# A change to a kernel

A Trainium2 kernel in raw Bass. Each change is traced through the code before it is run; then its result is given, and at the end why.

## The inputs

The reference program's inputs, by name, type and shape:

~~~text
L0_attn_x: float32 [2, 512, 256]
L0_attn_Wq: float32 [3, 256, 256]
L0_attn_Wk: float32 [3, 256, 256]
L0_attn_Wv: float32 [3, 256, 256]
L0_attn_fc_w: float32 [256, 256]
L0_attn_fc_b: float32 [256]
L0_ffn_W_up: float32 [1024, 256]
L0_ffn_W_gate: float32 [1024, 256]
L0_ffn_W_down: float32 [256, 1024]
L1_attn_W_Q: float32 [16, 256, 128]
L1_attn_W_K: float32 [16, 256, 128]
L1_attn_W_V: float32 [16, 256, 128]
L1_attn_W_O: float32 [16, 128, 256]
L1_attn_b_Q: float32 [16, 128]
L1_attn_b_K: float32 [16, 128]
L1_attn_b_V: float32 [16, 128]
L1_attn_b_O: float32 [256]
L1_ffn_weight: float32 [256, 256]
L1_ffn_bias: float32 [256]
~~~

## The kernel

This version passes the check below. Parts that the changes do not touch are left out, as marked.

~~~python
from contextlib import ExitStack
import concourse.bass as bass
from concourse import mybir
F32 = mybir.dt.float32
F32R = mybir.dt.float32r
BF16 = mybir.dt.bfloat16
ALU = mybir.AluOpType
ACT = mybir.ActivationFunctionType
AX = mybir.AxisListType
RADD = bass.bass_isa.ReduceOp.add
P = 128
D = 256
KD = D // P
HALVES = 2
SEQ = 512
CT = SEQ // P
TILES = HALVES * CT
EPS = 1e-5
H0 = 3
DE = 1024
ECH = DE // P
FFN_STEPS = HALVES * ECH
H1 = 16
DH = 128
PAIRS = H1 // 2
WINDOWS = 2 * H1
QSCALE = float(1.0 / (DH ** 0.5))
MASKED = -1e30
W_COLS = KD * 2 * DH
PACK = 4 * W_COLS + 6
QMAX = 127.0
QMIN = -128.0
ROUND = 1.5 * 2.0 ** 23
def build(nc, x, wq0, wk0, wv0, fcT, fcb, wupT, wgateT, wdownT, pack1, bo1, qw, qb, out):
    ctx = ExitStack()
    with ctx:
        def sb(name, shape, dt=F32, where=ctx):
            return where.enter_context(nc.sbuf_tensor(name, shape, dt))
        def sem(name):
            return ctx.enter_context(nc.semaphore(name))
        X = sb("X", [P, TILES, D])
        XN = sb("XN", [P, CT, D])
# ... lines 43 to 75 left out
        bv = sb("bv", [P, 2])
# ... lines 77 to 102 left out
        SIL = sb("SIL", [P, 3, SEQ])
        HID = sb("HID", [P, 3, SEQ])
# ... lines 105 to 110 left out
        V_hi = sb("V_hi", [P, TILES, 2 * DH], F32R)
        V_lo = sb("V_lo", [P, TILES, 2 * DH], F32R)
        PR = sb("PR", [P, CT, SEQ])
        PT_hi = sb("PT_hi", [P, CT, SEQ], F32R)
        PT_lo = sb("PT_lo", [P, CT, SEQ], F32R)
        Z_hi = sb("Z_hi", [P, 2, SEQ], F32R)
        Z_lo = sb("Z_lo", [P, 2, SEQ], F32R)
# ... lines 118 to 126 left out
        XQT = sb("XQT", [P, TILES, KD, P], BF16)
        OUT = sb("OUT", [P, TILES, D])
        bank = [ctx.enter_context(nc.psum_tensor(f"bank{i}", [P, 512], F32)) for i in range(8)]
# ... lines 130 to 133 left out
        ld_pack = sem("ld_pack")
        st_out = sem("st_out")
        pool_step, consts, masks = sem("pool_step"), sem("consts"), sem("masks")
        ln_stats, ln_aggr, ln_var = sem("ln_stats"), sem("ln_aggr"), sem("ln_var")
# ... lines 138 to 148 left out
        hid_hi, hid_lo, down_done = sem("hid_hi"), sem("hid_lo"), sem("down_done")
        wa_hi, wa_dve, wa_pool = sem("wa_hi"), sem("wa_dve"), sem("wa_pool")
        wb_dve, wb_pool, bv_ready = sem("wb_dve"), sem("wb_pool"), sem("bv_ready")
        pj_psum, pj_hi, pj_lo = sem("pj_psum"), sem("pj_hi"), sem("pj_lo")
        s_psum, s_max, s_exp, s_rec, p_norm = (sem(n) for n in ("s_psum", "s_max", "s_exp", "s_rec", "p_norm"))
        t_psum, pt_hi, t_free = sem("t_psum"), sem("pt_hi"), sem("t_free")
        z_psum, z_hi, z_free = sem("z_psum"), sem("z_hi"), sem("z_free")
        o_psum, o_free = sem("o_psum"), sem("o_free")
        q_absmax, q_scale, q_inv, q_clip, q_round = (
            sem(n) for n in ("q_absmax", "q_scale", "q_inv", "q_clip", "q_round"))
        q_ready, qt_psum, qt_done, y_psum = (sem(n) for n in ("q_ready", "qt_psum", "qt_done", "y_psum"))
        y_scaled, y_weighted = sem("y_scaled"), sem("y_weighted")
        y_product, y_done = sem("y_product"), sem("y_done")
        block = ctx.enter_context(nc.Block())
        EVEN = [("T", 0), ("T", 1), ("W", 2), ("O", 0), ("S", 0), ("T", 2), ("T", 3), ("S", 1), ("Q", 0), ("S", 2),
                ("O", 1), ("A", 0), ("K", 1), ("S", 3), ("V", 2)]
        ODD = [("T", 0), ("T", 1), ("W", 2), ("S", 0), ("Q", 0), ("T", 2), ("T", 3), ("S", 1), ("S", 2), ("K", 1),
               ("A", 0), ("S", 3), ("V", 2)]
        ODD_SPLITS = [("T", 0), ("T", 1), ("W", 2), ("S", 0), ("T", 2), ("T", 3), ("S", 1), ("Q", 0), ("S", 2),
                      ("K", 1), ("A", 0), ("S", 3)]
        def window_work(ww, first=False, last=False, splits=False):
            order = (EVEN, ODD_SPLITS if splits else ODD)[ww % 2]
            if last and ww == 2:
                order = [item for item in order if item[0] != "A"] + ([] if splits else [("A", 0)])
            if last and ww == 3 and splits:
                order = order[:2] + [("B", 0)] + order[2:]
            for kind, c in order:
                if first and kind == "O":
                    continue
                if last and ((ww >= 2 and kind in "QKV") or (ww == 3 and kind in "SW")):
                    continue
                yield kind, c
        LN_BANKS = {0: (0, 1), 1: (6, 7), 2: (0, 1), 3: (0, 1), 4: (0, 1), 5: (6, 7)}
        GF_USES = 2 * H0
        def y_use(s, j):
            return GF_USES + (j if s == 0 else 2 + 6 * (s - 1) + CT + j)
        def v_use(s, m):
            return GF_USES + 2 + 6 * s + m
        def pj0_bank(use):
            return bank[3 + use % 3]
        def q_bank(t):
            return bank[3 * (t % 2)][:].bitcast(BF16)
        GROUPS = ((0, CT), (CT, CT + 2), (CT + 2, TILES))
        def out_bank(last, r):
            return bank[5 if last and r == 1 else 7]
        def split_mm(pe, dst, a_hi, a_lo, b_hi, b_lo, first, last, share=False):
            pe.matmul(dst, a_hi, b_hi, start=first, stop=False, skip_group_check=share)
            pe.matmul(dst, a_hi, b_lo, start=False, stop=False, skip_group_check=share)
            return pe.matmul(dst, a_lo, b_hi, start=False, stop=last, skip_group_check=share)
        def half_cols(b, c=0, n=CT):
            return slice(b * SEQ + c * P, b * SEQ + (c + n) * P)
        @block.sync
        def _(sp):
            for h in range(H0):
                sp.dma_start(Wk_sb[:, KD * h:KD * (h + 1), :],
                             wk0[h].rearrange("(k p) e -> p k e", p=P)).then_inc(ld_qk0[h], 16)
                if h == 0:
                    sp.dma_start(X[:, 0:CT, :], x[0].rearrange("(c p) d -> p c d", p=P)).then_inc(ld_x[0], 16)
            sp.dma_start(X[:, CT:TILES, :], x[1].rearrange("(c p) d -> p c d", p=P)).then_inc(ld_x[1], 16)
            sp.dma_start(Wv_sb[:], wv0.rearrange("h (k p) e -> p (h k) e", p=P)).then_inc(ld_v0, 16)
            sp.dma_start(fcT_sb[:], fcT.rearrange("(k p) o -> p k o", p=P)).then_inc(ld_v0, 16)
            for i, w in enumerate((wupT, wgateT)):
                sp.dma_start(wraw[:, i, :].rearrange("p (k e) -> p k e", k=KD),
                             w.rearrange("(k p) e -> p k e", p=P)).then_inc(ld_w[i], 16)
            sp.dma_start(wraw[:, 2, :].rearrange("p (k d) -> p k d", k=ECH),
                         wdownT.rearrange("(k p) d -> p k d", p=P)).then_inc(ld_w[2], 16)
            sp.dma_start(stage[:], pack1[0]).then_inc(ld_pack, 16)
            with sp.Fori(1, PAIRS) as p:
                sp.wait_ge(wb_dve, p)
                sp.wait_ge(wb_pool, p)
                sp.dma_start(stage[:], pack1[p]).then_inc(ld_pack, 16)
            for b in range(HALVES):
                for c in range(CT):
                    t = CT * b + c
                    sp.wait_ge(y_done, t + 1)
                    sp.dma_start(out[b, c * P:(c + 1) * P, :], OUT[:, t, :]).then_inc(st_out, 16)
            sp.wait_ge(st_out, 16 * TILES)
        @block.tensor
        def _(pe):
            def layernorm_turn(k):
                b = k % 2
                b0, b1 = LN_BANKS[k]
                for c in range(CT):
                    pe.wait_ge(ln_norm, CT * k + c + 1)
                    for j, bk in enumerate((b0, b1)):
                        mm = pe.transpose(bank[bk][:, c * P:(c + 1) * P], XN[:, c, j * P:(j + 1) * P], ident[:])
                mm.then_inc(xt_psum, 1)
            pe.wait_ge(consts, 1)
            for g in range(GF_USES):
                h = g % H0
                pe.wait_ge(*((ld_qk0[h], 32) if g < H0 else (ld_v0, 32)))
                if g == 2:
                    layernorm_turn(0)
# ... lines 242 to 244 left out
                for e in range(KD):
                    for d in range(KD):
                        if g < H0:
                            lhs, rhs = Wq_sb[:, KD * h + d, e * P:(e + 1) * P], Wk_sb[:, KD * h + d, :]
                        else:
                            lhs, rhs = Wv_sb[:, KD * h + d, e * P:(e + 1) * P], fcT_sb[:, d, :]
                        mm = pe.matmul(dst[:, e * D:(e + 1) * D], lhs, rhs, start=(d == 0), stop=(d == KD - 1))
# ... lines 252 to 264 left out
            def project_y(s):
                b, h = divmod(s, H0)
                pe.wait_ge(xt_lo, 2 * (b + 1))
                for j in range(KD):
                    use = y_use(s, j)
                    pe.wait_ge(pj0_done, use - 2)
                    for k in range(KD):
                        mm = split_mm(pe, pj0_bank(use)[:], GF_hi[:, h, k, j * P:(j + 1) * P],
                                      GF_lo[:, h, k, j * P:(j + 1) * P], XT_hi[:, k, half_cols(b)],
                                      XT_lo[:, k, half_cols(b)], k == 0, k == KD - 1)
                    mm.then_inc(pj0_psum, 1)
            def scores0(s, m):
                b, h = divmod(s, H0)
                i = CT * s + m
                if i >= 3:
                    pe.wait_ge(s0_exp, i - 2)
                for k in range(KD):
                    mm = split_mm(pe, bank[i % 3][:], XT_hi[:, k, half_cols(b, m, 1)], XT_lo[:, k, half_cols(b, m, 1)],
                                  Y_hi[:, k, :], Y_lo[:, k, :], k == 0, k == KD - 1)
                mm.then_inc(s0_psum, 1)
            def values0(s, m):
                b, h = divmod(s, H0)
                use = v_use(s, m)
                pe.wait_ge(pj0_done, use - 2)
                for k in range(KD):
                    mm = split_mm(pe, pj0_bank(use)[:, 0:D], XT_hi[:, k, half_cols(b, m, 1)],
                                  XT_lo[:, k, half_cols(b, m, 1)], GF_hi[:, H0 + h, k, :], GF_lo[:, H0 + h, k, :],
                                  k == 0, k == KD - 1)
                mm.then_inc(pj0_psum, 1)
# ... lines 294 to 343 left out
            def down(q):
                b, e = divmod(q, ECH)
                pe.wait_ge(hid_lo, q + 1)
                if e == 0:
                    pe.wait_ge(x_added, CT * (HALVES + b))
                for c in range(CT):
                    dst = bank[6 + c // 2][:, (c % 2) * D:(c % 2 + 1) * D]
# ... lines 351 to 364 left out
            def project_qk(w, ww, which):
                b, h = divmod(ww % 4, 2)
                use3 = 3 * ww + which
                first_pair = isinstance(w, int) and w < 2
                if not (first_pair and use3 < 2):
                    pe.wait_ge(pj_lo, 3 * w + which - 1)
                for k in range(KD):
                    cols = slice(h * DH, (h + 1) * DH)
                    mm = split_mm(pe, bank[use3 % 2][:], W_hi[:, which, k, cols], W_lo[:, which, k, cols],
                                  XT_hi[:, k, half_cols(b)], XT_lo[:, k, half_cols(b)], k == 0, k == KD - 1)
                mm.then_inc(pj_psum, 1)
            def project_v(w, ww):
                b, part = divmod(ww % 4, 2)
                use3 = 3 * ww + 2
                pe.wait_ge(pj_lo, 3 * w + 1)
                for i in range(2):
                    c = 2 * part + i
                    for k in range(KD):
                        mm = split_mm(pe, bank[use3 % 2][:, i * 2 * DH:(i + 1) * 2 * DH],
                                      XT_hi[:, k, half_cols(b, c, 1)], XT_lo[:, k, half_cols(b, c, 1)],
                                      W_hi[:, 2, k, :], W_lo[:, 2, k, :], k == 0, k == KD - 1)
                mm.then_inc(pj_psum, 1)
            def scores(w, ww, c):
                slot = ww % 2
                if c == 0:
                    pe.wait_ge(pj_lo, 3 * w + 2)
                if not (isinstance(w, int) and w == 0 and c < 2):
                    pe.wait_ge(s_exp, 4 * w + c - 1)
                n = max((c + 1) * P, 2 * P)
                dst = bank[2 + c % 2]
                cols = slice(c * P, (c + 1) * P)
                pe.matmul(dst[:, 0:n], Q_hi[:, slot, cols], K_hi[:, slot, 0:n], start=True, stop=False)
                m0 = max(c - 1, 0) * P
                pe.matmul(dst[:, m0:m0 + 2 * P], ident_r[:], causal[:, P:3 * P] if c == 0 else causal[:, 0:2 * P],
                          start=False, stop=False, skip_group_check=True)
                pe.matmul(dst[:, 0:n], Q_hi[:, slot, cols], K_lo[:, slot, 0:n], start=False, stop=False)
                pe.matmul(dst[:, 0:n], Q_lo[:, slot, cols], K_hi[:, slot, 0:n], start=False,
                          stop=True).then_inc(s_psum, 1)
            def turn(w, c):
                pe.wait_ge(p_norm, 4 * w + c + 1)
                pe.wait_ge(t_free, 4 * w + c + 1)
                for j in range(c + 1):
                    mm = pe.transpose(bank[4 + c % 2][:, j * P:(j + 1) * P], PR[:, c, j * P:(j + 1) * P], ident[:])
                mm.then_inc(t_psum, 1)
            def attend(w, ww, p):
                b, h = divmod(ww, 2)
                pe.wait_ge(t_free, 4 * w + 6)
                pe.wait_ge(z_free, w + 1)
                if h == 0:
                    pe.wait_ge(pj_lo, 12 * p + 6 * (b + 1))
                for j in range(CT):
                    q0 = min(j * P, SEQ - 2 * P)
                    v = (slice(None), CT * b + j, slice(h * DH, (h + 1) * DH))
                    mm = split_mm(pe, bank[6][:, q0:SEQ], V_hi[v], V_lo[v], PT_hi[:, j, q0:SEQ], PT_lo[:, j, q0:SEQ],
                                  j == 0, j == CT - 1, share=True)
                mm.then_inc(z_psum, 1)
            def project_out(p, b, r, last=False):
                if r == 0:
                    pe.wait_ge(wb_dve, p + 1)
                    pe.wait_ge(wb_pool, p + 1)
                    pe.wait_ge(z_free, 4 * p + 2 * b + 3)
                if not (last and r == 1):
                    pe.wait_ge(o_free, 4 * p + 2 * b + r + 1)
                for i in range(2):
                    cols = slice((2 * r + i) * P, (2 * r + i + 1) * P)
                    for h in range(2):
                        mm = split_mm(pe, out_bank(last, r)[:, i * D:(i + 1) * D], Z_hi[:, h, cols], Z_lo[:, h, cols],
                                      WO_hi[:, h, :], WO_lo[:, h, :], h == 0, h == 1)
                mm.then_inc(o_psum, 1)
            def window(p, ww, first=False, last=False):
                w = 4 * p + ww
                for kind, c in window_work(ww, first, last):
                    if kind == "T":
                        turn(w, c)
                    elif kind == "S":
                        scores(w + 1, ww + 1, c)
                    elif kind == "A":
                        attend(w, ww % 4, p + ww // 4)
                    elif kind == "V":
                        if ww == 2:
                            pe.wait_ge(wa_pool, 2 * p + 4)
                        project_v(w + 2, ww + 2)
                    elif kind == "O":
                        project_out(p, 0 if ww == 2 else 1, c)
                    elif kind in "QK":
                        if ww == 2:
                            pe.wait_ge(wa_dve, 2 * p + 3 + c)
                            if kind == "K":
                                pe.wait_ge(wa_pool, 2 * p + 3)
                        if first and kind == "Q":
                            pe.wait_ge(z_free, 1)
                            pe.wait_ge(o_free, 1)
                        project_qk(w + 2, ww + 2, c)
            def int8_linear(g):
# ... lines 459 to 465 left out
                for t in range(*GROUPS[g]):
                    pe.wait_ge(qt_done, t + 1)
                    if t >= 2:
                        pe.wait_ge(*((y_scaled, t - 1) if t - 2 < CT else (y_product, t - 1 - CT)))
                    for k in range(KD):
                        mm = pe.matmul(bank[1 + t % 2][:, 0:D], XQT[:, t, k, :], wqT[:, k, :],
# ... lines 472 to 500 left out
        def _(act):
# ... lines 502 to 505 left out
            for dst, row in ((fcb_bc, fcb), (bo_bc, bo1), (qb_bc, qb)):
                act.dma_start(dst[:], row.rearrange("(a d) -> a d", a=1).to_broadcast([P, D])).then_inc(ld_bias, 16)
            def layernorm_hi(k):
                b = k % 2
                act.wait_ge(xt_psum, k + 1)
                for j, bk in enumerate(LN_BANKS[k]):
                    act.copy(XT_hi[:, j, half_cols(b)], bank[bk][:]).then_inc(xt_hi, 1)
            for g in range(GF_USES):
                act.wait_ge(pj0_psum, g + 1)
                act.mul(GF_hi[:, g, :, :].rearrange("p k e -> p (k e)"), pj0_bank(g)[:],
                        1.0 / D ** 0.5 if g < H0 else 1.0 / H0).then_inc(pj0_hi, 1)
                if g == 1:
                    layernorm_hi(0)
            def y_hi(s):
                for j in range(KD):
                    use = y_use(s, j)
                    act.wait_ge(pj0_psum, use + 1)
                    act.copy(Y_hi[:, j, :], pj0_bank(use)[:]).then_inc(pj0_hi, 1)
            y_hi(0)
            for s in range(HALVES * H0):
                def exp0(m):
                    i = CT * s + m
                    act.wait_ge(s0_max, i + 1)
                    if s > 0:
                        act.wait_ge(e0_lo, CT * (s - 1) + m + 1)
                    act.activation(E0[:, m, :], bank[i % 3][:], ACT.Exp, bias=nmax0[:, m:m + 1], scale=1.0,
                                   accum_out=sum0[:, m:m + 1]).then_inc(s0_exp, 1)
                def v_hi(m):
                    use = v_use(s, m)
                    act.wait_ge(pj0_psum, use + 1)
                    act.wait_ge(r0, CT * s + m + 1)
                    act.activation(V0_hi[:, m, :], pj0_bank(use)[:, 0:D], ACT.Copy,
                                   scale=rec0[:, m:m + 1]).then_inc(pj0_hi, 1)
                for m in range(CT):
                    exp0(m)
# ... lines 541 to 548 left out
            def silu(q):
                act.wait_ge(up_psum, q + 1)
                if q >= 3:
                    act.wait_ge(prod_done, q - 2)
                act.activation(SIL[:, q % 3, :], bank[2 + q % 2][:], ACT.Silu, scale=tscale[:, 0:1]).then_inc(silu_done, 1)
            def hidden_hi(q):
                act.wait_ge(prod_done, q + 1)
                if q >= 3:
                    act.wait_ge(down_done, q - 2)
                act.copy(HID_hi[:, q % 3, :], HID[:, q % 3, :]).then_inc(hid_hi, 1)
            layernorm_hi(2)
            act.wait_ge(t_step, 2)
            for q in range(FFN_STEPS):
# ... lines 562 to 564 left out
                if q == ECH - 2:
                    layernorm_hi(3)
                if q == FFN_STEPS - 2:
                    layernorm_hi(4)
            hidden_hi(FFN_STEPS - 1)
            def project_hi(w, ww, which):
                b, h = divmod(ww % 4, 2)
                use3 = 3 * ww + which
                act.wait_ge(pj_psum, 3 * w + which + 1)
                src = bank[use3 % 2][:]
                if which == 2:
                    t0 = CT * b + 2 * h
                    ins = act.copy(V_hi[:, t0:t0 + 2, :].rearrange("p t e -> p (t e)"), src)
                else:
                    dst = (Q_hi, K_hi)[which][:, ww % 2, :]
                    ins = act.activation(dst, src, ACT.Identity, bias=bqk[:, 2 * which + h:2 * which + h + 1], scale=1.0)
                ins.then_inc(pj_hi, 1)
            def exp1(w, c):
                act.wait_ge(s_max, 4 * w + c + 1)
                act.activation(PR[:, c, 0:(c + 1) * P], bank[2 + c % 2][:, 0:(c + 1) * P], ACT.Exp,
                               bias=nmax1[:, c:c + 1], scale=1.0, accum_out=sum1[:, c:c + 1]).then_inc(s_exp, 1)
            def probs_hi(w, c):
                act.wait_ge(t_psum, 4 * w + c + 1)
                act.copy(PT_hi[:, 0:c + 1, c * P:(c + 1) * P],
                         bank[4 + c % 2][:, 0:(c + 1) * P].rearrange("p (j q) -> p j q", q=P)).then_inc(pt_hi, 1)
            def z_high(w, h):
                act.wait_ge(z_psum, w + 1)
                act.activation(Z_hi[:, h, :], bank[6][:], ACT.Identity, bias=bv[:, h:h + 1], scale=1.0).then_inc(z_hi, 1)
            act.wait_ge(wa_dve, 2)
            for which in range(3):
                project_hi(0, 0, which)
            exp1(0, 0)
            exp1(0, 1)
            project_hi(1, 1, 0)
            exp1(0, 2)
            project_hi(1, 1, 1)
            exp1(0, 3)
            layernorm_hi(5)
            def window(p, ww, first=False, last=False):
                w = 4 * p + ww
                for kind, c in window_work(ww, first, last, splits=True):
                    if kind == "T":
                        probs_hi(w, c)
                    elif kind == "S":
                        exp1(w + 1, c)
                    elif kind == "A":
                        if ww % 4 == 0:
                            act.wait_ge(bv_ready, p + ww // 4 + 1)
                        z_high(w, ww % 2)
                    elif kind == "B":
                        z_high(w - 1, 0)
                    elif kind in "QK":
                        if ww == 2:
                            act.wait_ge(wa_dve, 2 * p + 3 + c)
                        project_hi(w + 2, ww + 2, c)
                    elif kind == "W":
                        project_hi(w + 1, ww + 1, c)
            def quantised(g):
                act.wait_ge(q_round, g + 1)
                for t in range(*GROUPS[g]):
                    act.activation(XQ_b[:, t, :], XQ2[:, t % CT, :], ACT.Copy, bias=-ROUND, scale=1.0).then_inc(q_ready, 1)
            def int8_turned(g):
                for t in range(*GROUPS[g]):
                    act.wait_ge(qt_psum, t + 1)
                    act.copy(XQT[:, t, :, :].rearrange("p k n -> p (k n)"), q_bank(t)[:, 0:D]).then_inc(qt_done, 1)
            def scale_tokens():
                act.wait_ge(q_scale, 1)
                for t in range(CT):
                    act.wait_ge(y_psum, t + 1)
                    act.activation(OUT[:, t, :], bank[1 + t % 2][:, 0:D], ACT.Copy,
                                   scale=xs[:, t:t + 1]).then_inc(y_scaled, 1)
            window(0, 0, first=True)
            with act.Fori(0, PAIRS - 1) as p:
                for ww in range(1, 5):
                    window(p, ww)
            for ww in range(1, 4):
                window(PAIRS - 1, ww, last=True)
            for g in range(len(GROUPS)):
                quantised(g)
# ... lines 644 to 647 left out
        def _(pool):
# ... lines 649 to 661 left out
            def rstd(k, c0=0, c1=CT):
                pool.wait_ge(ln_var, k + 1 + (c0 > 0))
                pool.tensor_tensor(ln_rs[:, c0:c1], ln_ve[:, c0:c1], neg_half[:, c0:c1], ALU.pow).then_inc(ln_rstd, 1)
            def add_bias(k, bias, c0=0, c1=CT):
                b = k % 2
                pool.wait_ge(ln_norm, CT * k + c1)
                for c in range(c0, c1):
                    t = CT * b + c
                    pool.tensor_tensor(X[:, t, :], X[:, t, :], bias[:], ALU.add).then_inc(x_biased, 1)
            rstd(0)
            pool.wait_ge(ld_bias, 48)
# ... lines 673 to 684 left out
            def split_a(p, i):
                pool.wait_ge(wa_hi, 3 * p + i + 1)
                pool.tensor_tensor(W_lo[:, i, :, :].rearrange("p k e -> p (k e)"),
                                   stage[:, i * W_COLS:(i + 1) * W_COLS],
                                   W_hi[:, i, :, :].rearrange("p k e -> p (k e)"), ALU.subtract).then_inc(wa_pool, 1)
            def split_b(p):
                pool.wait_ge(wb_dve, p + 1)
                pool.tensor_tensor(WO_lo[:].rearrange("p h o -> p (h o)"), stage[:, 3 * W_COLS:4 * W_COLS],
                                   WO_hi[:].rearrange("p h o -> p (h o)"), ALU.subtract).then_inc(wb_pool, 1)
# ... lines 694 to 720 left out
            def window(p, ww, last=False):
                w = 4 * p + ww
                if not (last and ww == 3):
                    normalise(w + 1, 0)
                    if ww == 4:
                        split_b(p + 1)
                    if ww == 1 and not last:
                        split_a(p + 1, 1)
                    normalise(w + 1, 1)
                    if last and ww == 2:
                        rstd(6)
                    if ww == 1 and not last:
                        split_a(p + 1, 2)
            rstd(5)
# ... lines 735 to 738 left out
            window(0, 0)
            with pool.Fori(0, PAIRS - 1) as p:
                for ww in range(1, 5):
                    window(p, ww)
            for ww in range(1, 4):
                window(PAIRS - 1, ww, last=True)
            add_bias(6, qb_bc)
            rstd(7, 0, 2)
            rstd(7, 2, CT)
            for t in range(CT):
                pool.wait_ge(y_scaled, t + 1)
                pool.tensor_tensor(OUT[:, t, :], OUT[:, t, :], ws_bc[:], ALU.mult).then_inc(y_weighted, 1)
            add_bias(7, qb_bc, 0, 2)
            add_bias(7, qb_bc, 2, CT)
        @block.vector
        def _(dve):
            def ln_statistics(k, c0=0, c1=CT):
                b = k % 2
                for c in range(c0, c1):
                    dve.bn_stats(ln_st[:, c, :], X[:, CT * b + c, :]).then_inc(ln_stats, 1)
            def ln_variance(k, c0=0, c1=CT):
                dve.wait_ge(ln_stats, CT * k + c1)
                for c in range(c0, c1):
                    dve.bn_aggr(ln_mv[:, c, :], ln_st[:, c, :]).then_inc(ln_aggr, 1)
                dve.wait_ge(ln_aggr, CT * k + c1)
                dve.tensor_scalar(ln_ve[:, c0:c1], ln_mv[:, c0:c1, 1], EPS, None, ALU.add).then_inc(ln_var, 1)
            def ln_normalise(k, c0=0, c1=CT, part=0):
                b = k % 2
                dve.wait_ge(ln_rstd, k + 1 + part)
                for c in range(c0, c1):
                    dve.tensor_scalar(XN[:, c, :], X[:, CT * b + c, :], ln_mv[:, c, 0:1], ln_rs[:, c:c + 1],
                                      ALU.subtract, ALU.mult).then_inc(ln_norm, 1)
            def layernorm(k):
                ln_statistics(k)
                ln_variance(k)
                ln_normalise(k)
            def layernorm_lo(k, signals=(xt_lo, xt_lo)):
                b = k % 2
                for j, bk in enumerate(LN_BANKS[k]):
                    dve.wait_ge(xt_hi, 2 * k + j + 1)
                    dve.tensor_tensor(XT_lo[:, j, half_cols(b)], bank[bk][:], XT_hi[:, j, half_cols(b)],
                                      ALU.subtract).then_inc(signals[j], 1)
            dve.wait_ge(ld_x[0], 16)
            layernorm(0)
            def int8_weights(step):
                if step == 0:
                    dve.wait_ge(ld_qw, 16)
                    dve.tensor_reduce(qam[:], qw_sb[:], AX.X, ALU.max, apply_absolute_value=True).then_inc(qw_step, 1)
                elif step == 1:
                    dve.wait_ge(qw_step, 1)
# ... lines 789 to 799 left out
                elif step == 3:
                    dve.wait_ge(qw_step, 5)
                    dve.tensor_scalar(qw_sb[:], qw_sb[:], QMIN, ROUND, ALU.max, ALU.add).then_inc(qw_step, 1)
                    dve.wait_ge(qw_step, 6)
                    dve.tensor_scalar(wq_b[:], qw_sb[:], ROUND, None, ALU.subtract).then_inc(qw_diag, 1)
# ... lines 805 to 828 left out
            def y_low(s):
                for j in range(KD):
                    use = y_use(s, j)
                    acts[0] += 1
                    dve.wait_ge(pj0_hi, acts[0])
                    dve.tensor_tensor(Y_lo[:, j, :], pj0_bank(use)[:], Y_hi[:, j, :],
                                      ALU.subtract).then_inc(pj0_done, 1)
            def max0(s, m):
                i = CT * s + m
                dve.wait_ge(s0_psum, i + 1)
                dve.tensor_reduce(nmax0[:, m:m + 1], bank[i % 3][:], AX.X, ALU.max, negate=True).then_inc(s0_max, 1)
            def after_exp0(s, m):
                i = CT * s + m
                dve.wait_ge(s0_exp, i + 1)
                dve.reciprocal(rec0[:, m:m + 1], sum0[:, m:m + 1]).then_inc(r0, 1)
                dve.tensor_copy(E0_hi[:, m, :], E0[:, m, :]).then_inc(e0_hi, 1)
            def v_low(s, m):
                use = v_use(s, m)
                acts[0] += 1
                dve.wait_ge(pj0_hi, acts[0])
                dve.scalar_tensor_tensor(V0_lo[:, m, :], pj0_bank(use)[:, 0:D], rec0[:, m:m + 1], V0_hi[:, m, :],
                                         ALU.mult, ALU.subtract).then_inc(pj0_done, 1)
            def ternary_abs(i):
                dve.wait_ge(ld_w[i], 16)
                dve.tensor_reduce(w_abs[:, i:i + 1], wraw[:, i, :], AX.X, ALU.add,
                                  apply_absolute_value=True).then_inc(t_abs, 1)
            def ternary_scales():
                dve.wait_ge(t_sum, 1)
                dve.tensor_scalar(tscale[:], w_sum[:], 1.0 / (DE * D), 1e-8, ALU.mult, ALU.add).then_inc(t_step, 1)
                dve.wait_ge(t_step, 1)
                dve.tensor_scalar(thalf[:], tscale[:], 0.5, None, ALU.mult)
                dve.tensor_scalar(tnhalf[:], tscale[:], -0.5, None, ALU.mult)
                dve.tensor_scalar(gdscale[:], tscale[:, 1:2], tscale[:, 2:3], None, ALU.mult).then_inc(t_step, 1)
            def ternary(i, dst):
                dve.wait_ge(t_step, 2)
                if i > 0:
                    dve.wait_ge(t_ready, i)
                dve.tensor_scalar(tneg[:], wraw[:, i, :], tnhalf[:, i:i + 1], None, ALU.is_lt).then_inc(t_neg, 1)
                dve.wait_ge(t_neg, i + 1)
                dve.scalar_tensor_tensor(dst, wraw[:, i, :], thalf[:, i:i + 1], tneg[:], ALU.is_gt,
                                         ALU.subtract).then_inc(t_ready, 1)
            def add_half(b, stage_no, psum_of, scalar=None):
                for c in range(CT):
                    t = CT * b + c
                    dve.wait_ge(x_biased, CT * (b + 1)) if stage_no == 0 else None
                    src = bank[6 + c // 2][:, (c % 2) * D:(c % 2 + 1) * D]
                    if scalar is None:
                        dve.tensor_tensor(X[:, t, :], src, X[:, t, :], ALU.add).then_inc(x_added, 1)
                    else:
                        dve.scalar_tensor_tensor(X[:, t, :], src, scalar, X[:, t, :], ALU.mult,
                                                 ALU.add).then_inc(x_added, 1)
                dve.wait_ge(x_added, CT * (HALVES * stage_no + b + 1))
            T_up2 = T_up[:].rearrange("p k e -> p (k e)")
            T_gate2 = T_gate[:].rearrange("p k e -> p (k e)")
# ... lines 883 to 917 left out
            def load_a(p, part):
                raw = stage[:, part * W_COLS:(part + 1) * W_COLS]
                high = W_hi[:, part, :, :].rearrange("p k e -> p (k e)")
                low = W_lo[:, part, :, :].rearrange("p k e -> p (k e)")
                b0 = 4 * W_COLS + 2 * part
                if part == 0:
                    dve.wait_ge(ld_pack, 16 * p + 16)
                    dve.tensor_scalar(high, raw, QSCALE, None, ALU.mult).then_inc(wa_hi, 1)
                    dve.tensor_scalar(bqk[:, 0:2], stage[:, b0:b0 + 2], QSCALE, None, ALU.mult)
                    dve.wait_ge(wa_hi, 3 * p + 1)
                    dve.scalar_tensor_tensor(low, raw, QSCALE, high, ALU.mult, ALU.subtract).then_inc(wa_dve, 1)
                elif part == 1:
                    dve.tensor_copy(high, raw).then_inc(wa_hi, 1)
                    dve.tensor_copy(bqk[:, 2:4], stage[:, b0:b0 + 2]).then_inc(wa_dve, 1)
                else:
                    dve.tensor_copy(high, raw).then_inc(wa_hi, 1)
            def load_bv(p):
                dve.wait_ge(ld_pack, 16 * p + 16)
                dve.tensor_copy(bv[:], stage[:, 4 * W_COLS + 4:4 * W_COLS + 6]).then_inc(bv_ready, 1)
            def load_b(p):
                dve.tensor_copy(WO_hi[:].rearrange("p h o -> p (h o)"),
                                stage[:, 3 * W_COLS:4 * W_COLS]).then_inc(wb_dve, 1)
# ... lines 940 to 942 left out
            for q in range(FFN_STEPS):
# ... lines 944 to 970 left out
                if q == FFN_STEPS - 2:
                    layernorm_lo(4)
            dve.memset(PT_hi[:, CT - 1, 2 * P:3 * P].bitcast(F32), 0.0).then_inc(t_free, 1)
            dve.memset(PT_lo[:, CT - 1, 2 * P:3 * P].bitcast(F32), 0.0).then_inc(t_free, 1)
            def project_lo(w, ww, which):
                b, h = divmod(ww % 4, 2)
                use3 = 3 * ww + which
                dve.wait_ge(pj_hi, 3 * w + which + 1)
                src = bank[use3 % 2][:]
                if which == 2:
                    t0 = CT * b + 2 * h
                    flat = lambda t: t[:, t0:t0 + 2, :].rearrange("p t e -> p (t e)")
                    ins = dve.tensor_tensor(flat(V_lo), src, flat(V_hi), ALU.subtract)
                else:
                    hi, lo = ((Q_hi, Q_lo), (K_hi, K_lo))[which]
                    ins = dve.scalar_tensor_tensor(lo[:, ww % 2, :], src, bqk[:, 2 * which + h:2 * which + h + 1],
                                                   hi[:, ww % 2, :], ALU.add, ALU.subtract)
                ins.then_inc(pj_lo, 1)
            def max1(w, c):
                dve.wait_ge(s_psum, 4 * w + c + 1)
                dve.tensor_reduce(nmax1[:, c:c + 1], bank[2 + c % 2][:, 0:(c + 1) * P], AX.X, ALU.max,
                                  negate=True).then_inc(s_max, 1)
            def recip1(w, part):
                c0, c1 = ((0, CT - 1), (CT - 1, CT))[part]
                dve.wait_ge(s_exp, 4 * w + c1)
                dve.reciprocal(rec1[:, c0:c1], sum1[:, c0:c1]).then_inc(s_rec, 1)
            def probs_lo(w, c):
                dve.wait_ge(pt_hi, 4 * w + c + 1)
                dve.tensor_tensor(PT_lo[:, 0:c + 1, c * P:(c + 1) * P],
                                  bank[4 + c % 2][:, 0:(c + 1) * P].rearrange("p (j q) -> p j q", q=P),
                                  PT_hi[:, 0:c + 1, c * P:(c + 1) * P], ALU.subtract).then_inc(t_free, 1)
            def z_low(w, h):
                dve.wait_ge(z_hi, w + 1)
                dve.scalar_tensor_tensor(Z_lo[:, h, :], bank[6][:], bv[:, h:h + 1], Z_hi[:, h, :], ALU.add,
                                         ALU.subtract).then_inc(z_free, 1)
            def add_out(p, b, r, last=False):
                dve.wait_ge(o_psum, 4 * p + 2 * b + r + 1)
                rows = X[:, CT * b + 2 * r:CT * b + 2 * r + 2, :].rearrange("p t d -> p (t d)")
                dve.tensor_tensor(rows, out_bank(last, r)[:], rows, ALU.add).then_inc(o_free, 1)
            project_lo(0, 0, 0)
            project_lo(0, 0, 1)
            dve.wait_ge(down_done, FFN_STEPS)
            add_half(1, 1, None, gdscale[:, 0:1])
            max1(0, 0)
            max1(0, 1)
            ln_statistics(5)
            project_lo(0, 0, 2)
            ln_variance(5)
            project_lo(1, 1, 0)
            max1(0, 2)
            dve.wait_ge(xt_psum, 5)
            ln_normalise(5)
            project_lo(1, 1, 1)
            recip1(0, 0)
            max1(0, 3)
            recip1(0, 1)
            layernorm_lo(5, (z_free, o_free))
            def window(p, ww, first=False, last=False):
                w = 4 * p + ww
                for kind, c in window_work(ww, first, last, splits=True):
                    if kind == "T":
                        probs_lo(w, c)
                    elif kind == "S":
                        max1(w + 1, c)
                        if first and c == 0:
                            load_bv(0)
                            load_b(0)
                        if c == CT - 2 and ww == 1 and not last:
                            dve.wait_ge(pj_lo, 12 * p + 10)
                            load_a(p + 1, 0)
                        if c == CT - 2 and ww % 2 == 1:
                            recip1(w + 1, 0)
                        if last and ww == 2 and c == CT - 1:
                            dve.wait_ge(o_free, 4 * PAIRS - 2)
                            ln_statistics(6, 0, 2)
                        if c == CT - 1:
                            recip1(w + 1, 1)
                    elif kind == "A":
                        if ww % 4 == 0:
                            dve.wait_ge(bv_ready, p + ww // 4 + 1)
                        z_low(w, ww % 2)
                    elif kind == "B":
                        z_low(w - 1, 0)
                    elif kind == "O":
                        add_out(p, 0 if ww == 2 else 1, c)
                        if ww == 4 and c == 1:
                            dve.wait_ge(z_free, 4 * p + 5)
                            load_bv(p + 1)
                            load_b(p + 1)
                    elif kind in "QK":
                        project_lo(w + 2, ww + 2, c)
                        if kind == "K" and ww == 1 and not last:
                            dve.wait_ge(pj_lo, 12 * p + 11)
                            load_a(p + 1, 1)
                    elif kind == "W":
                        project_lo(w + 1, ww + 1, c)
                        if ww == 2 and not last:
                            load_a(p + 1, 2)
                    if ww % 2 == 0 and ((kind == "O" and c == 1) if not (first or last) else
                                        (kind == "S" and c == CT - 2)):
                        recip1(w + 1, 0)
                    if last and ww == 2 and (kind, c) == ("S", CT - 1):
                        dve.wait_ge(o_free, 4 * PAIRS - 1)
                        ln_statistics(6, 2, CT)
                        ln_variance(6)
                    if last and ww == 3 and (kind, c) == ("T", CT - 1):
                        ln_normalise(6)
                        for step in (token_absmax, token_scale, token_inverse, clip_above, clip_below):
                            step(0)
            def token_absmax(g):
                t0, t1 = GROUPS[g]
                dve.wait_ge(ln_norm, CT * 6 + t1)
                dve.tensor_reduce(xam[:, t0:t1], XN[:, t0 % CT:t0 % CT + t1 - t0, :], AX.X, ALU.max,
                                  apply_absolute_value=True).then_inc(q_absmax, 1)
            def token_scale(g):
                t0, t1 = GROUPS[g]
                dve.wait_ge(q_absmax, g + 1)
                dve.tensor_scalar(xs[:, t0:t1], xam[:, t0:t1], 1.0 / QMAX, 1e-12, ALU.mult, ALU.max).then_inc(q_scale, 1)
            def token_inverse(g):
                t0, t1 = GROUPS[g]
                dve.wait_ge(q_scale, g + 1)
                dve.reciprocal(xinv[:, t0:t1], xs[:, t0:t1]).then_inc(q_inv, 1)
            def clip_above(g):
                dve.wait_ge(q_inv, g + 1)
                if g == 1:
                    dve.wait_ge(q_round, 1)
                for t in range(*GROUPS[g]):
                    c = t % CT
                    last = dve.tensor_scalar(XQ1[:, c, :], XN[:, c, :], xinv[:, t:t + 1], QMAX, ALU.mult, ALU.min)
                last.then_inc(q_clip, 1)
            def clip_below(g):
                t0, t1 = GROUPS[g]
                c = slice(t0 % CT, t0 % CT + t1 - t0)
                dve.wait_ge(q_clip, g + 1)
                if g == 1:
                    dve.wait_ge(q_ready, CT)
                dve.tensor_scalar(XQ2[:, c, :], XQ1[:, c, :], QMIN, ROUND, ALU.max, ALU.add).then_inc(q_round, 1)
            def dequantise(g):
                for t in range(*GROUPS[g]):
                    dve.wait_ge(y_psum, t + 1)
                    dve.scalar_tensor_tensor(OUT[:, t, :], bank[1 + t % 2][:, 0:D], xs[:, t:t + 1], ws_bc[:],
                                             ALU.mult, ALU.mult).then_inc(y_product, 1)
            def finish(g):
                for t in range(*GROUPS[g]):
                    dve.wait_ge(*((y_weighted, t + 1) if t < CT else (y_product, t + 1 - CT)))
                    dve.wait_ge(x_biased, 2 * TILES + t + 1)
                    dve.tensor_tensor(OUT[:, t, :], OUT[:, t, :], X[:, t, :], ALU.add).then_inc(y_done, 1)
            window(0, 0, first=True)
            dve.wait_ge(x_biased, 2 * TILES)
            with dve.Fori(0, PAIRS - 1) as p:
                for ww in range(1, 5):
                    window(p, ww)
            for ww in range(1, 4):
                window(PAIRS - 1, ww, last=True)
            for r in range(2):
                add_out(PAIRS - 1, 1, r, last=True)
                dve.wait_ge(o_free, 4 * PAIRS + r)
                ln_statistics(7, 2 * r, 2 * r + 2)
                ln_variance(7, 2 * r, 2 * r + 2)
            ln_normalise(7, 0, 2)
            token_absmax(1)
            ln_normalise(7, 2, CT, 1)
            token_scale(1)
            token_absmax(2)
            token_inverse(1)
            token_scale(2)
            clip_above(1)
            token_inverse(2)
            clip_below(1)
            clip_above(2)
            clip_below(2)
            finish(0)
            for g in (1, 2):
                dequantise(g)
                finish(g)
def kernel(**inputs):
    import numpy as np
    import concourse.bacc as bacc
    from concourse.bass_utils import run_bass_kernel_spmd
    def arr(name):
        return np.ascontiguousarray(inputs[name])
    def by_pair(w):
        w = w.reshape(PAIRS, 2, KD, P, DH).transpose(0, 3, 2, 1, 4)
        return w.reshape(PAIRS, P, W_COLS)
    wo = arr("L1_attn_W_O").reshape(PAIRS, 2, DH, D).transpose(0, 2, 1, 3).reshape(PAIRS, P, W_COLS)
    biases = [arr(f"L1_attn_b_{n}").reshape(PAIRS, 2, DH).transpose(0, 2, 1) for n in "QKV"]
    pack = np.concatenate([by_pair(arr(f"L1_attn_W_{n}")) for n in "QKV"] + [wo] + biases, axis=2)
    arrays = {
# ... lines 1159 to 1168 left out
    aps = [nc.dram_tensor(n, a.shape, mybir.dt.from_np(a.dtype), kind="ExternalInput").ap() for n, a in arrays.items()]
    out = nc.dram_tensor("out", (HALVES, SEQ, D), F32, kind="ExternalOutput").ap()
# ... lines 1171 to 1173 left out
~~~

## The check

Each version is built for the chip and then run in the instruction-level simulator with its race detector on. The run must end, and the outputs must be finite and agree with the reference within bounds. A version can fail by a data race, a semaphore race, a deadlock, NaN or inf, wrong values, a read of memory that it has not written, or a refusal by the build. The simulator fills memory that was never written with NaN and refuses most reads of bytes that still belong to an earlier tile.

## Change 1, to the kernel above

~~~diff
--- before.py
+++ after.py
@@ -158,20 +158,21 @@
             sem(n) for n in ("q_absmax", "q_scale", "q_inv", "q_clip", "q_round"))
         q_ready, qt_psum, qt_done, y_psum = (sem(n) for n in ("q_ready", "qt_psum", "qt_done", "y_psum"))
         y_scaled, y_weighted = sem("y_scaled"), sem("y_weighted")
-        y_product, y_done = sem("y_product"), sem("y_done")
+        y_product = sem("y_product")
+        y_out, y_done = sem("y_out"), sem("y_done")
         block = ctx.enter_context(nc.Block())
         EVEN = [("T", 0), ("T", 1), ("W", 2), ("O", 0), ("S", 0), ("T", 2), ("T", 3), ("S", 1), ("Q", 0), ("S", 2),
                 ("O", 1), ("A", 0), ("K", 1), ("S", 3), ("V", 2)]
         ODD = [("T", 0), ("T", 1), ("W", 2), ("S", 0), ("Q", 0), ("T", 2), ("T", 3), ("S", 1), ("S", 2), ("K", 1),
                ("A", 0), ("S", 3), ("V", 2)]
-        ODD_SPLITS = [("T", 0), ("T", 1), ("W", 2), ("S", 0), ("T", 2), ("T", 3), ("S", 1), ("Q", 0), ("S", 2),
-                      ("K", 1), ("A", 0), ("S", 3)]
+        EVEN_SPLITS = [("T", 0), ("T", 1), ("W", 2), ("O", 0), ("S", 0), ("T", 2), ("T", 3), ("S", 1), ("Q", 0), ("S", 2), ("O", 1), ("A", 0), ("K", 1), ("S", 3)]
+        ODD_SPLITS = [("T", 0), ("T", 1), ("S", 0), ("W", 2), ("Q", 0), ("T", 2), ("T", 3), ("S", 1), ("S", 2), ("K", 1), ("A", 0), ("S", 3)]
         def window_work(ww, first=False, last=False, splits=False):
-            order = (EVEN, ODD_SPLITS if splits else ODD)[ww % 2]
+            order = ((EVEN_SPLITS, ODD_SPLITS) if splits else (EVEN, ODD))[ww % 2]
             if last and ww == 2:
                 order = [item for item in order if item[0] != "A"] + ([] if splits else [("A", 0)])
             if last and ww == 3 and splits:
-                order = order[:2] + [("B", 0)] + order[2:]
+                order = [("T", c) for c in range(CT)] + [("B", 0), ("A", 0)]
             for kind, c in order:
                 if first and kind == "O":
                     continue
@@ -189,6 +190,8 @@
         def q_bank(t):
             return bank[3 * (t % 2)][:].bitcast(BF16)
         GROUPS = ((0, CT), (CT, CT + 2), (CT + 2, TILES))
+        def z_bank(w):
+            return bank[1 if isinstance(w, int) and w == WINDOWS - 1 else 6]
         def out_bank(last, r):
             return bank[5 if last and r == 1 else 7]
         def split_mm(pe, dst, a_hi, a_lo, b_hi, b_lo, first, last, share=False):
@@ -217,11 +220,10 @@
                 sp.wait_ge(wb_dve, p)
                 sp.wait_ge(wb_pool, p)
                 sp.dma_start(stage[:], pack1[p]).then_inc(ld_pack, 16)
-            for b in range(HALVES):
+            for b, ready in ((1, y_done), (0, y_out)):
                 for c in range(CT):
-                    t = CT * b + c
-                    sp.wait_ge(y_done, t + 1)
-                    sp.dma_start(out[b, c * P:(c + 1) * P, :], OUT[:, t, :]).then_inc(st_out, 16)
+                    sp.wait_ge(ready, c + 1)
+                    sp.dma_start(out[b, c * P:(c + 1) * P, :], OUT[:, CT * b + c, :]).then_inc(st_out, 16)
             sp.wait_ge(st_out, 16 * TILES)
         @block.tensor
         def _(pe):
@@ -409,13 +411,14 @@
             def attend(w, ww, p):
                 b, h = divmod(ww, 2)
                 pe.wait_ge(t_free, 4 * w + 6)
-                pe.wait_ge(z_free, w + 1)
+                if not (isinstance(w, int) and w == WINDOWS - 1):
+                    pe.wait_ge(z_free, w + 1)
                 if h == 0:
                     pe.wait_ge(pj_lo, 12 * p + 6 * (b + 1))
                 for j in range(CT):
                     q0 = min(j * P, SEQ - 2 * P)
                     v = (slice(None), CT * b + j, slice(h * DH, (h + 1) * DH))
-                    mm = split_mm(pe, bank[6][:, q0:SEQ], V_hi[v], V_lo[v], PT_hi[:, j, q0:SEQ], PT_lo[:, j, q0:SEQ],
+                    mm = split_mm(pe, z_bank(w)[:, q0:SEQ], V_hi[v], V_lo[v], PT_hi[:, j, q0:SEQ], PT_lo[:, j, q0:SEQ],
                                   j == 0, j == CT - 1, share=True)
                 mm.then_inc(z_psum, 1)
             def project_out(p, b, r, last=False):
@@ -589,7 +592,7 @@
                          bank[4 + c % 2][:, 0:(c + 1) * P].rearrange("p (j q) -> p j q", q=P)).then_inc(pt_hi, 1)
             def z_high(w, h):
                 act.wait_ge(z_psum, w + 1)
-                act.activation(Z_hi[:, h, :], bank[6][:], ACT.Identity, bias=bv[:, h:h + 1], scale=1.0).then_inc(z_hi, 1)
+                act.activation(Z_hi[:, h, :], z_bank(w)[:], ACT.Identity, bias=bv[:, h:h + 1], scale=1.0).then_inc(z_hi, 1)
             act.wait_ge(wa_dve, 2)
             for which in range(3):
                 project_hi(0, 0, which)
@@ -599,7 +602,6 @@
             exp1(0, 2)
             project_hi(1, 1, 1)
             exp1(0, 3)
-            layernorm_hi(5)
             def window(p, ww, first=False, last=False):
                 w = 4 * p + ww
                 for kind, c in window_work(ww, first, last, splits=True):
@@ -618,6 +620,8 @@
                             act.wait_ge(wa_dve, 2 * p + 3 + c)
                         project_hi(w + 2, ww + 2, c)
                     elif kind == "W":
+                        if first:
+                            layernorm_hi(5)
                         project_hi(w + 1, ww + 1, c)
             def quantised(g):
                 act.wait_ge(q_round, g + 1)
@@ -750,6 +754,9 @@
                 pool.tensor_tensor(OUT[:, t, :], OUT[:, t, :], ws_bc[:], ALU.mult).then_inc(y_weighted, 1)
             add_bias(7, qb_bc, 0, 2)
             add_bias(7, qb_bc, 2, CT)
+            for t in range(CT):
+                pool.wait_ge(y_weighted, t + 1)
+                pool.tensor_tensor(OUT[:, t, :], OUT[:, t, :], X[:, t, :], ALU.add).then_inc(y_out, 1)
         @block.vector
         def _(dve):
             def ln_statistics(k, c0=0, c1=CT):
@@ -1001,7 +1008,7 @@
                                   PT_hi[:, 0:c + 1, c * P:(c + 1) * P], ALU.subtract).then_inc(t_free, 1)
             def z_low(w, h):
                 dve.wait_ge(z_hi, w + 1)
-                dve.scalar_tensor_tensor(Z_lo[:, h, :], bank[6][:], bv[:, h:h + 1], Z_hi[:, h, :], ALU.add,
+                dve.scalar_tensor_tensor(Z_lo[:, h, :], z_bank(w)[:], bv[:, h:h + 1], Z_hi[:, h, :], ALU.add,
                                          ALU.subtract).then_inc(z_free, 1)
             def add_out(p, b, r, last=False):
                 dve.wait_ge(o_psum, 4 * p + 2 * b + r + 1)
@@ -1024,7 +1031,6 @@
             recip1(0, 0)
             max1(0, 3)
             recip1(0, 1)
-            layernorm_lo(5, (z_free, o_free))
             def window(p, ww, first=False, last=False):
                 w = 4 * p + ww
                 for kind, c in window_work(ww, first, last, splits=True):
@@ -1063,20 +1069,21 @@
                             dve.wait_ge(pj_lo, 12 * p + 11)
                             load_a(p + 1, 1)
                     elif kind == "W":
+                        if first:
+                            layernorm_lo(5, (z_free, o_free))
                         project_lo(w + 1, ww + 1, c)
                         if ww == 2 and not last:
                             load_a(p + 1, 2)
                     if ww % 2 == 0 and ((kind == "O" and c == 1) if not (first or last) else
                                         (kind == "S" and c == CT - 2)):
                         recip1(w + 1, 0)
-                    if last and ww == 2 and (kind, c) == ("S", CT - 1):
+                    if last and ww == 3 and (kind, c) == ("T", 1):
                         dve.wait_ge(o_free, 4 * PAIRS - 1)
                         ln_statistics(6, 2, CT)
+                    if last and ww == 3 and (kind, c) == ("T", CT - 1):
                         ln_variance(6)
-                    if last and ww == 3 and (kind, c) == ("T", CT - 1):
+                    if last and ww == 3 and kind == "B":
                         ln_normalise(6)
-                        for step in (token_absmax, token_scale, token_inverse, clip_above, clip_below):
-                            step(0)
             def token_absmax(g):
                 t0, t1 = GROUPS[g]
                 dve.wait_ge(ln_norm, CT * 6 + t1)
@@ -1112,7 +1119,7 @@
                                              ALU.mult, ALU.mult).then_inc(y_product, 1)
             def finish(g):
                 for t in range(*GROUPS[g]):
-                    dve.wait_ge(*((y_weighted, t + 1) if t < CT else (y_product, t + 1 - CT)))
+                    dve.wait_ge(y_product, t + 1 - CT)
                     dve.wait_ge(x_biased, 2 * TILES + t + 1)
                     dve.tensor_tensor(OUT[:, t, :], OUT[:, t, :], X[:, t, :], ALU.add).then_inc(y_done, 1)
             window(0, 0, first=True)
@@ -1122,11 +1129,19 @@
                     window(p, ww)
             for ww in range(1, 4):
                 window(PAIRS - 1, ww, last=True)
-            for r in range(2):
-                add_out(PAIRS - 1, 1, r, last=True)
-                dve.wait_ge(o_free, 4 * PAIRS + r)
-                ln_statistics(7, 2 * r, 2 * r + 2)
-                ln_variance(7, 2 * r, 2 * r + 2)
+            token_absmax(0)
+            token_scale(0)
+            add_out(PAIRS - 1, 1, 0, last=True)
+            token_inverse(0)
+            dve.wait_ge(o_free, 4 * PAIRS)
+            ln_statistics(7, 0, 2)
+            ln_variance(7, 0, 2)
+            clip_above(0)
+            add_out(PAIRS - 1, 1, 1, last=True)
+            clip_below(0)
+            dve.wait_ge(o_free, 4 * PAIRS + 1)
+            ln_statistics(7, 2, CT)
+            ln_variance(7, 2, CT)
             ln_normalise(7, 0, 2)
             token_absmax(1)
             ln_normalise(7, 2, CT, 1)
@@ -1139,7 +1154,6 @@
             clip_below(1)
             clip_above(2)
             clip_below(2)
-            finish(0)
             for g in (1, 2):
                 dequantise(g)
                 finish(g)
~~~

### Trace

1. Hunks in order:
 - Semaphore `y_out` is added.
 - `EVEN_SPLITS` is EVEN without V. `ODD_SPLITS` puts S0 before W2 and Q0 before T2. For the last ww=3 the splitters run T0..T3, B, A.
 - `z_bank(w)` is bank 1 for w=31 and bank 6 otherwise. It is used in `attend`, `z_high` and `z_low`.
 - sync stores half 1 on `y_done` 1..4, then half 0 on `y_out` 1..4.
 - `attend(31)` drops its `z_free` wait.
 - `layernorm_hi(5)` and `layernorm_lo(5)` move into W of the first window.
 - pool gains four adds OUT+X.
 - vector moves the statistics, variance and normalisation of turn 6, moves quantisation of group 0 among the last `add_out` calls, and loses `finish(0)`.

2. Does dropping V from the even splitters lose work? In the scalar and vector windows V matches no branch; `kind in "QK"` excludes it. V results are split by `W` through `project_hi/lo(w + 1, ww + 1, 2)`. The even order is otherwise unchanged.

3. New odd order, middle trip w=5 (p=1, ww=1).
 - PE runs T0, T1, S0, Q0, T2, T3, S1, S2, K1, A0, S3, V2.
 - S0 is `scores(6, 2, 0)` and waits `pj_lo` 20, which is K of w=6, split in window 4. It also waits `s_exp` 23, already reached. So max1(6,0) and exp1(6,0) can run before W.
 - Q0 is use 21 and waits `pj_lo` 20. K1 waits 21, given by W (V of w=6), which both splitters run before T2.
 - `pj_psum` order stays V6, Q7, K7 on every engine, so the counts 21, 22, 23 match. No cycle.

4. Buffers under that order.
 - exp1(6,0) writes `PR[:, 0]`. Scalar has passed `t_psum` 22 in probs_hi(5,1), so the transpose read is complete.
 - Q of w=7 goes into slot 1 and overwrites Q of w=5. Scalar has done exp1(5,3), behind `s_max` and `s_psum` of the last score of w=5, so that read is over.
 - `load_a(p + 1, 0)` waits `pj_lo` 12p+10 = 22, Q of w=7. That is now issued earlier and still required, so W and `bqk` are free.

5. Moved layernorm 5: can anyone need it earlier?
 - First window on PE: T0, T1, S0 (needs `pj_lo` 5, split in the prologue), T2, T3, S1, then Q0, which waits `z_free` 1 and `o_free` 1.
 - Scalar and vector run T0, T1, W, and W supplies both signals from `xt_hi` 11 and 12. T0 and T1 need only `p_norm` and `t_free`. `t_free` starts at 2 from the memsets.
 - XT half 1 is first read by that Q0 (ww=2, b=1); scores use Q and K, and `project_v(1, 1)` has b=0.
 - `attend(0)` waits `z_free` 1 before it writes bank 6. Bank 7 is first written by `project_out`, after `o_free` 1. The PE prologue is not printed; its call of `layernorm_turn(5)` does not move.

6. Last windows, w=30 then 31.
 - PE: in 30, T0, T1, O0, S0, T2, T3, S1, S2, O1, S3, A; in 31, T0..T3, A.
 - The splitters in 31 run T0..T3, then B (z of 30, bank 6), then A (z of 31, bank 1). Turns wait only `p_norm` and `t_free` (125..128), so delaying B blocks no turn. `attend(31)` waits `t_free` 130 = 2 + 128, given by probs_lo(31,3).
 - `z_high(w - 1, 0)` passes 30, so it reads bank 6. Inside Fori `w` is not an int, so bank 6 again.

7. Is bank 1 free when `attend(31)` writes? Its last user is V of w=31, use3=11, bank 1. `attend(30)`, h=0, waits `pj_lo` 12·7+12 = 96, and that count comes from project_lo(31,2), which itself followed the scalar read. PE order carries the wait to `attend(31)`. Free.

8. Is bank 1 read out before `int8_linear` writes it at t=0? The printed line waits `qt_done` 1. That follows `qt_psum`, `q_ready` and `q_round` 1. `clip_below(0)` now sits after `add_out(7,1,0)`, whose `o_psum` 31 follows `project_out` waiting `z_free` 28+2+3 = 33. The initial 1 plus 32 gives 33, so z_low(31) has finished. Ordered.

9. Z buffers: z_high(30) overwrites `Z_hi[:, 0]`, which O0 and O1 of window 30 read. `z_psum` 31 comes from `attend(30)`, after O1 in PE order, and the Trainium skill's TensorE page has matmuls complete in program order. Closed.

10. Turn 6.
 - At S3 of window 30 `o_free` 30 = 1+29 covers tiles 0 and 1. At T1 of 31 `o_free` 31 covers tiles 2 and 3. `ln_variance(6)` waits `ln_stats` 28 and gives `ln_var` 7.
 - Pool waits there in `rstd(6)`, which stands after normalise(31,0) and (31,1). So T0..T3 of 31 do not need anything behind the blocked instruction.
 - `ln_rstd` 7 then opens `ln_normalise(6)` at B.

11. Tail on vector.
 - token_absmax(0) waits `ln_norm` 28; the step waits `q_absmax`, `q_scale`, `q_inv`, `q_clip` at 1 stay inside each function.
 - `add_out` r=0 waits `o_psum` 31; statistics wait `o_free` 32; r=1 waits 32, then 33. `ln_var` reaches 8 and 9.
 - `XN` 0..1 is rewritten after clip_below(0) waited `q_clip` 1, so the reads of clip_above(0) are done. XQ1 is guarded by `q_round` 1, XQ2 by `q_ready` 4.

12. Could the delay of group 0 hang? clip_below(0) now needs `project_out` r=1. If PE waited for group 0's quantised tiles between r=0 and r=1 there would be a cycle. The PE tail is not printed. The printed r=1 path skips `o_free` and takes bank 5, which suits two back-to-back projections. Open only through unseen lines.

13. Pool adds. OUT is guarded by `y_weighted` t+1. X tile t was written by `add_bias(6)` on the same queue with no `x_biased` wait. Could it be stale? The GPSIMD page warns about partitions written by a different core; here each core reads its own partitions. The wait on `y_weighted` also follows a later pool instruction, and the page on PSUM makes this queue strict FIFO, so add_bias(6) precedes that signal. No fault found.

14. Stores: `finish` for t=4..7 waits `y_product` 1..4 and `x_biased` 21..24 and gives `y_done` 1..4. Pool gives `y_out` 1..4 once per tile, after the add. `st_out` ends at 128. No remaining user needs `finish(0)`. Pool's y_scaled loop and add_bias(7) precede the new adds, so vector is not held by them.

15. Weighing: no certain fault on any printed path. The riskiest new access is `attend(31)` into bank 1 without `z_free`; `pj_lo` 96 closes it going in and `z_free` 33 going out. The residual doubt is the unseen PE tail order of step 12. The forecast is a pass.

Verdict before the run: it passes the check (chance of passing: 88 in 100).

### Result

The version passed the check.

## Why change 1 passed

A near version deadlocked:

~~~text
DeadlockException: Deadlock detected!
simulate(): machine quiescent with 36 timeline(s) still parked — deadlock:
  core 0 I-1517: parked on SemWait { wait: SyncWait { sync_type: semaphore, id: 160, ant_name: Some("pj_lo"), wait_mode: sem_ge_reg, wait_value: None, wait_reg: Some("PE_tmp_1514") }, receive_overhead_ns: 29 }
  core 0 I-2610: parked on SemWait { wait: SyncWait { sync_type: semaphore, id: 162, ant_name: Some("s_max"), wait_mode: sem_ge_reg, wait_value: None, wait_reg: Some("Activation_tmp_2607") }, receive_overhead_ns: 8 }
~~~

From that version to this one (the hunks that bear on the fault; 16 others are left out):

~~~diff
--- before.py
+++ after.py
@@ -165,11 +166,12 @@
         ODD = [("T", 0), ("T", 1), ("W", 2), ("S", 0), ("Q", 0), ("T", 2), ("T", 3), ("S", 1), ("S", 2), ("K", 1),
                ("A", 0), ("S", 3), ("V", 2)]
-        ODD_SPLITS = [("T", 0), ("T", 1), ("W", 2), ("S", 0), ("T", 2), ("T", 3), ("S", 1), ("S", 2), ("Q", 0), ("K", 1), ("A", 0), ("S", 3)]
+        EVEN_SPLITS = [("T", 0), ("T", 1), ("W", 2), ("O", 0), ("S", 0), ("T", 2), ("T", 3), ("S", 1), ("Q", 0), ("S", 2), ("O", 1), ("A", 0), ("K", 1), ("S", 3)]
+        ODD_SPLITS = [("T", 0), ("T", 1), ("S", 0), ("W", 2), ("Q", 0), ("T", 2), ("T", 3), ("S", 1), ("S", 2), ("K", 1), ("A", 0), ("S", 3)]
         def window_work(ww, first=False, last=False, splits=False):
-            order = (EVEN, ODD_SPLITS if splits else ODD)[ww % 2]
+            order = ((EVEN_SPLITS, ODD_SPLITS) if splits else (EVEN, ODD))[ww % 2]
             if last and ww == 2:
                 order = [item for item in order if item[0] != "A"] + ([] if splits else [("A", 0)])
             if last and ww == 3 and splits:
-                order = order[:2] + [("B", 0)] + order[2:]
+                order = [("T", c) for c in range(CT)] + [("B", 0), ("A", 0)]
             for kind, c in order:
                 if first and kind == "O":
~~~

The riskiest spot is the self-wait in the vector window. At S2 of ww=1 the vector code runs `dve.wait_ge(pj_lo, 12 * p + 10)` before `load_a(p + 1, 0)`. Count 12p+10 is Q of w=4p+3, raised by this engine's own `project_lo` at item Q. The new `ODD_SPLITS` keeps `("Q", 0)` before `("S", 2)`, so the count exists when the wait is met.

The near version's list had `("S", 2), ("Q", 0)`. At p=0, w=1, `pj_lo` stands at 9: five from the prologue, then V1, Q2, K2 and V2. Vector waits for 10, which only its later Q can give. The tensor engine still issues K, A and S3, then `project_v` waits `pj_lo` 3·3+1 = 10. That is likely I-1517. The scalar engine passes Q, K and A, then `exp1(2, 3)` waits `s_max` 12 while vector has given 11. That is likely I-2610. The message shows neither value nor trip. The vector wait itself is not among the two printed lines.

The deciding rule comes from the code: where only an engine's own stream can give a count, it must raise that count before it waits for it. S0 ahead of W is harmless, since `max1` and `exp1` of chunk 0 need nothing from V.

On a chip. No chip run of this version is shown, and a pass in the simulator leaves that open.

The trace in hindsight. The forecast was right. Steps 3 and 4 decided it, only in part: step 4 recounts `12p+10 = 22` as Q of w=7 and notes Q is issued earlier. It used that for W and `bqk`, and never said that vector would wait on itself if Q followed S2. Steps 5, 10 and 12 lean on left-out lines: the tensor prologue, the body of `normalise` and the tensor tail. The pass settles step 12's doubt about a cycle through the last projections in the simulator. In step 13 it is the wait on `y_weighted`, raised by a pool instruction later than `add_bias(6)`, that carries it.

To carry over. When a per-engine work list is reordered, check each wait hidden inside an item against the increments of that same engine: here Q must precede S2, because S2 carries the `pj_lo` wait on Q's own count.
